# A change to a kernel

A Trainium2 kernel in Tile for eight cores. Each change is traced through the code before it is run; then its result is given, and at the end why.

## The inputs

From the reference program:

~~~python
kernel_name = 'mk_adj_preln_d1_adj_256_335a5b'
_drawn_inputs = setup_float32
def setup_float32(seed: int = 0):
    np.random.seed(seed)
    _w = jnp.asarray
    def _rec_inputs():
        import jax
        import jax.numpy as jnp
        _gk = jax.random.key(0)
        x = -0.000929 + 1 * jax.random.normal(jax.random.fold_in(_gk, 1), (8192, 256), jnp.float32)
        _a = jax.random.bernoulli(jax.random.fold_in(_gk, 2), 0.00390625, (8192, 8192))
        _a = jnp.logical_or(_a, jnp.eye(8192, dtype=bool))
        _af = _a.astype(jnp.float32)
        _af = _af * jax.random.uniform(jax.random.fold_in(_gk, 3), (8192, 8192), jnp.float32, 0.05, 1)
        adj = _af
        return x, adj
    x, adj = _rec_inputs()
    def _L0_gnn_setup():
        import jax, jax.numpy as jnp
        import numpy as np
        N = 4096
        IN = 256
        H = 8
        D = 32
        ALPHA = 0.2
        key = jax.random.key(0)
        ks = jax.random.split(key, 9)
        xav = lambda k, sh: jax.random.normal(k, sh, jnp.float32) * np.float32(np.sqrt(2.0 / (sh[0] + sh[-1])))
        return {'x': jax.random.normal(ks[0], (N, IN), jnp.float32), 'adj_matrix': jax.random.uniform(ks[1], (N, N), jnp.float32), 'W': xav(ks[2], (H * D, IN)), 'We': xav(ks[3], (H, 1)), 'be': jnp.zeros((H,), jnp.float32), 'a_src': xav(ks[4], (H, D)), 'a_dst': xav(ks[5], (H, D)), 'Wr': xav(ks[6], (H * D, IN)), 'br': jnp.zeros((H * D,), jnp.float32)}
    _L0_gnn_all = _L0_gnn_setup()
    _L0_gnn_in = {k: v for k, v in _L0_gnn_all.items() if k in ('W', 'We', 'be', 'a_src', 'a_dst', 'Wr', 'br', )}
    del _L0_gnn_all
    return {
        "x": x,
        "adj": adj,
        "L0_gnn_W": _L0_gnn_in["W"],
        "L0_gnn_We": _L0_gnn_in["We"],
        "L0_gnn_be": _L0_gnn_in["be"],
        "L0_gnn_a_src": _L0_gnn_in["a_src"],
        "L0_gnn_a_dst": _L0_gnn_in["a_dst"],
        "L0_gnn_Wr": _L0_gnn_in["Wr"],
        "L0_gnn_br": _L0_gnn_in["br"],
    }
def setup_float32(seed=0):
    import zlib
    import numpy as np
    out = dict(_drawn_inputs(seed))
    spreads = {'L0_gnn_be': (0.0, 0.8), 'L0_gnn_br': (0.0, 0.1)}
    factors = {'L0_gnn_We': 3.947, 'L0_gnn_a_src': 2.776}
    for name, (base, spread) in spreads.items():
        noise = np.random.default_rng([zlib.crc32(name.encode()), seed]).standard_normal(out[name].shape)
        drawn = base * np.exp(spread * noise) if base else spread * noise
        out[name] = jnp.asarray(drawn.astype(out[name].dtype))
    for name, factor in factors.items():
        out[name] = (out[name] * factor).astype(out[name].dtype)
    return out
def setup_inputs():
    return {k: jnp.asarray(v).astype(jnp.bfloat16) for k, v in setup_float32(0).items()}
~~~

## The kernel

This version passes the check below. Parts that the changes do not touch are left out, as marked.

~~~python
import collections
import contextlib
import concourse.bass as bass
from concourse import mybir
BF = mybir.dt.bfloat16
F16 = mybir.dt.float16
F32 = mybir.dt.float32
U32 = mybir.dt.uint32
ACT = mybir.ActivationFunctionType
ALU = mybir.AluOpType
AX = mybir.AxisListType
NCORE = 8
N = 8192
R = N // NCORE
NT = R // 128
F = 256
H = 8
D = 32
FH = F + H
TW = FH
PW = F + 2 * H
NP = 32
GQ = 4
HP = NP // GQ
KR = 36
KL = 40
L = 56
KO = L - KR
CG = KR - KO
NS = NP + KR
NFL = 64 + CG + 2
# ... lines 32 to 38 left out
def kernel(tc, ins, outs):
    nc = tc.nc
    x, adj = ins["x"], ins["adj"]
    W, We, be = ins["L0_gnn_W"], ins["L0_gnn_We"], ins["L0_gnn_be"]
    a_src, a_dst = ins["L0_gnn_a_src"], ins["L0_gnn_a_dst"]
    Wr, br = ins["L0_gnn_Wr"], ins["L0_gnn_br"]
    out = outs[0]
    groups = [list(range(NCORE))]
    table = nc.dram_tensor("node_table", [N, TW], BF)
    oall = nc.dram_tensor("out_all", [NT, NCORE, 128, F], BF)
    xrd = nc.dram_tensor("residual", [NT, 128, F], F32)
# ... lines 50 to 52 left out
    es = contextlib.ExitStack()
    with outer, es:
        cst = outer.enter_context(tc.sbuf_pool(name="cst", bufs=1))
        pad = es.enter_context(tc.sbuf_pool(name="pad", bufs=3))
        pc = es.enter_context(tc.sbuf_pool(name="pc", bufs=2))
        pO = es.enter_context(tc.sbuf_pool(name="pO", bufs=1))
        ET = mybir.EngineType
        with tc.manual_schedule(engines={ET.Pool}):
            ident = cst.tile([128, 128], BF, name="ident")
# ... lines 62 to 64 left out
            hmask = cst.tile([128, 2, H], BF, name="hmask")
# ... lines 66 to 70 left out
            pks = []
# ... lines 72 to 80 left out
        with tc.manual_schedule(engines={ET.Pool}):
            nc.gpsimd.tensor_copy(w_f[:], w_bf[:])
            nc.gpsimd.tensor_copy(id16[:], ident[:])
            for h in range(H):
                nc.gpsimd.tensor_scalar(wI[:, h, :], ident[:], w_f[:, h:h + 1], None, op0=ALU.mult)
        pcol_i = cst.tile([128, 2], mybir.dt.int32, name="pcol_i")
        nc.gpsimd.iota(pcol_i[:], pattern=[[1, 2]], base=0, channel_multiplier=8)
        pcol = cst.tile([128, 2], F32, name="pcol")
        nc.vector.tensor_copy(pcol[:], pcol_i[:])
        ones1 = cst.tile([1, 128], BF, name="ones1")
        nc.vector.memset(ones1[:], 1.0)
        onec = cst.tile([128, 1], BF, name="onec")
        nc.vector.memset(onec[:], 1.0)
        s_hl = cst.tile([128, NT, 2, H], BF, name="s_hl")
        T = cst.tile([128, NCORE, NT * TW], BF, name="T")
        pD = es.enter_context(tc.sbuf_pool(name="pD", bufs=4))
        early = contextlib.ExitStack()
        pE = early.enter_context(tc.sbuf_pool(name="pE", bufs=8))
        a_early = []
        def load(t, i, pool):
# ... lines 101 to 210 stand in the diff
            return a_in
# ... lines 212 to 223 stand in the diff
                pend.popleft()()
        def merge(t, cands):
            sl = pc.tile([128, NP + KL], F32, name="sl", bufs=8)
            res = pc.tile([128, 168], F32, name="res", bufs=1)
            lu = pc.tile([128, NP], U32, name="lu")
            lf = pc.tile([128, NP], F16, name="lf")
            c4 = cands[:].rearrange("p (a b) k -> p a b k", b=2)
            V = nc.vector
            do = pend.append
            do(lambda: V.tensor_tensor(res[:, 0:32], c4[:, :, 0, 0], c4[:, :, 1, 0], op=ALU.min))
# ... lines 234 to 240 stand in the diff
            def round_drop(r):
# ... lines 242 to 252 stand in the diff
                    if extra:
                        do(extra.pop(0))
                    do(round_drop(r))
            pend.extend(extra)
            if t % 2:
                do(lambda: V.tensor_copy(res[:, 0:KR], sl[:, NP:NS][:, ::-1]))
            do(lambda: V.tensor_tensor(fl[:, 64:65], fl[:, 64:65], sl[:, NP + KR:NP + KR + 1], op=ALU.max))
            if t % 2:
                do(lambda: V.tensor_copy(sl[:, NP:NS], res[:, 0:KR]))
            av = sl[:].bitcast(BF).rearrange("p (k two) -> p k two", two=2)[:, 0:NS, 1]
            lists[t] = (sl, av)
        def gather_rows(idx, n, name, bufs):
            gs = []
            for k0 in range(0, n, n // 2):
                g = pD.tile([128, n // 2, TW], BF, name=name, bufs=bufs)
                for k in range(n // 2):
                    nc.gpsimd.indirect_dma_start(
                        out=g[:, k, :], out_offset=None, in_=table[:, :],
                        in_offset=bass.IndirectOffsetOnAxis(ap=idx[:, k0 + k:k0 + k + 1], axis=0))
                gs.append(g)
            return gs
        def gather_own(idx):
            return gather_rows(idx, KO, "GO", 7)
        def gather_first(sl, av):
            ji = pc.tile([128, KR], U32, name="ji", bufs=8)
            nc.vector.tensor_scalar(ji[:], sl[:, NP:NS].bitcast(U32), 0x1FFF, None, op0=ALU.bitwise_and)
            jf = pc.tile([128, CG], F32, name="jf", bufs=4)
            nc.vector.scalar_tensor_tensor(jf[:], av[:, NP + KO:NS], 0.0, ji[:, KO:KR], op0=ALU.is_gt, op1=ALU.mult)
            return gather_own(ji), jf
        def gather_rest(slB, avB, avA, jfA):
            ji = pc.tile([128, KR], U32, name="ji", bufs=8)
            nc.vector.tensor_scalar(ji[:], slB[:, NP:NS].bitcast(U32), 0x1FFF, None, op0=ALU.bitwise_and)
            jf = pc.tile([128, CG], F32, name="jf", bufs=4)
            nc.vector.scalar_tensor_tensor(jf[:], avB[:, NP:NP + CG], 0.0, ji[:, 0:CG], op0=ALU.is_gt, op1=ALU.mult)
            nc.vector.tensor_tensor(jf[:], jf[:], jfA[:], op=ALU.add)
            idx = pc.tile([128, CG], U32, name="idx", bufs=4)
            nc.vector.tensor_scalar(idx[:], jf[:], float(N - 1), None, op0=ALU.min)
            ov = pc.tile([128, CG], F32, name="ov", bufs=1)
# ... lines 291 to 297 stand in the diff
                u = t // 2
                if t % 2 == 0:
                    g0, jfs[u] = gather_first(*lists[t])
                    gds[u] = [g0]
                else:
                    gds[u] += gather_rest(*lists[t], lists[t - 1][1], jfs[u])
# ... lines 304 to 317 stand in the diff
            mk = pc.tile([128, NS], BF, name="mk")
            nc.vector.tensor_scalar(mk[:], av, 0.0, -BIG, op0=ALU.is_le, op1=ALU.mult)
            zp = psZ.tile([128, 2, 512], F32, name="zp")
            for b, (k0, k1) in enumerate(SPLIT):
                n = k1 - k0
                zb = zp[:, b, 0:n * H].rearrange("p (k h) -> p k h", h=H)
                nc.tensor.matmul(zb, ident[:], mk[:, k0:k1].unsqueeze(2).to_broadcast([128, n, H]), start=True, stop=False)
                for q in range(2):
                    nc.tensor.matmul(zb, ident[:], s_hl[:, t, q, :].unsqueeze(1).to_broadcast([128, n, H]),
                                     start=False, stop=False)
                for h in range(H):
                    nc.tensor.matmul(zb[:, :, h], wI[:, h, :], av[:, k0:k1], start=False, stop=False)
            return zp
        def add_target(zp, run):
            g, n, z0 = run
            b = int(z0 >= NP)
            c0 = (z0 - SPLIT[b][0]) * H
            nc.tensor.matmul(zp[:, b, c0:c0 + n * H].rearrange("p (k h) -> p k h", h=H), id16[:],
                             g[:, 0:n, F:FH].bitcast(F16), start=False, stop=z0 + n == SPLIT[b][1])
        def onehot_masks(t, hf):
            n = 128 * NP // 2
            bc = pB.tile([128, n], F16, name="bc")
            nc.sync.dma_start(out=bc[:], in_=lbounce[t, hf * n:(hf + 1) * n].unsqueeze(0).to_broadcast([128, n]))
            oh = pB.tile([128, 2, n], BF, name="oh")
            for b in range(2):
                nc.vector.tensor_scalar(oh[:, b, :], bc[:], pcol[:, b:b + 1], None, op0=ALU.is_equal)
            return oh
        def onehot_rows(oh, g):
            G = pG.tile([128, HP, TW], BF, name="G")
            ohv = oh[:].rearrange("p b (g e s) -> p b g e s", g=GQ // 2, s=HP)
            for s2 in range(HP // 2):
                pg = psG.tile([128, 2, 512], F32, name="pg")
                for q in range(2):
                    s = 2 * s2 + q
                    for b in range(2):
                        blk = 2 * (g * HP + s) + b
                        nc.tensor.matmul(pg[:, q, 0:TW], ohv[:, b, g % (GQ // 2), :, s],
                                         T[:, blk // NT, (blk % NT) * TW:(blk % NT + 1) * TW],
                                         start=b == 0, stop=b == 1)
                nc.scalar.copy(G[:, 2 * s2:2 * s2 + 2, :], pg[:, :, 0:TW])
            return G
        def new_z():
            return pc.tile([128, NS, H], F32, name="z", bufs=1)
        def leaky(z, zp, b):
            k0, k1 = SPLIT[b]
            zb = zp[:, b, 0:(k1 - k0) * H].rearrange("p (k h) -> p k h", h=H)
            nc.vector.tensor_tensor(z[:, k0:k1, :], z[:, k0:k1, :], zb, op=ALU.max)
        def scaled(z, zp, b):
            k0, k1 = SPLIT[b]
            zb = zp[:, b, 0:(k1 - k0) * H].rearrange("p (k h) -> p k h", h=H)
            nc.scalar.activation(z[:, k0:k1, :], zb, ACT.Copy, scale=0.2)
        def exps(z):
            nm = pc.tile([128, H], F32, name="nm", bufs=3)
            nc.vector.tensor_reduce(nm[:], z[:].rearrange("p k h -> p h k"), axis=AX.X, op=ALU.max, negate=True)
            P2 = pc.tile([128, NS, H, 2], BF, name="P2")
            l2 = pc.tile([128, H], F32, name="l2", bufs=3)
            for h in range(H):
                nc.scalar.activation(P2[:, :, h, :], z[:, :, h].unsqueeze(2).to_broadcast([128, NS, 2]), ACT.Exp,
                                     bias=nm[:, h:h + 1], accum_out=l2[:, h:h + 1])
            return P2, l2
        def weigh(P2, acc, run, shared):
            g, n, z0 = run
            p2 = P2[:, z0:z0 + n, :, :]
            if not shared:
                dst = g
            else:
                dst = pM.tile([128, CG // 2, F], BF, name="M")
            v = lambda ap: ap[:, :, 0:F].rearrange("p k (h d two) -> p k h d two", h=H, two=2)
            nc.vector.tensor_tensor(v(dst[:]), v(g[:]), p2.unsqueeze(3).to_broadcast([128, n, H, D // 2, 2]), op=ALU.mult)
            for k in range(n):
                nc.tensor.matmul(acc[:], ident[:], dst[:, k, 0:F], start=z0 + k == 0, stop=z0 + k == NS - 1)
        def normalize(t, acc, xr, l2):
            rl = pc.tile([128, H], F32, name="rl")
            nc.vector.reciprocal(rl[:], l2[:])
            o1 = pO.tile([128, F], F32, name="o1")
            nc.vector.scalar_tensor_tensor(o1[:].rearrange("p (h d) -> p h d", h=H),
                                           acc[:].rearrange("p (h d) -> p h d", h=H), 2.0,
                                           rl[:].unsqueeze(2).to_broadcast([128, H, D]), op0=ALU.mult, op1=ALU.mult)
            ot = pO.tile([128, F], BF, name="ot", bufs=2)
            nc.vector.tensor_tensor(ot[:], o1[:], xr[:], op=ALU.add)
            with tc.collective(replica_groups=groups, shared_outs=[oall[t, :, :, :]], sems=1) as cc:
                (rv,) = cc.sems
                inc = cc.remote_dma_broadcast_einops(oall[t, :, :, :], ot[:], remote_sem=rv, repeat="R p f -> S R p f")
                cc.wait_inc(rv, inc, acquire=[oall[t, :, :, :]])
# ... lines 402 to 410 stand in the diff
        psG = es.enter_context(tc.psum_pool(name="psG", bufs=2))
        psA = es.enter_context(tc.psum_pool(name="psA", bufs=2))
        psZ = es.enter_context(tc.psum_pool(name="psZ", bufs=1))
        def first_rows(t):
            ohs = [onehot_masks(t, 0), onehot_masks(t, 1)]
# ... lines 416 to 551 stand in the diff
            with tc.sbuf_pool(name="again", bufs=1) as again, tc.psum_pool(name="agp", bufs=1) as agp:
                full = recount(tc, adj, fl, again)
                total2 = mark_sum(tc, mark(tc, full, groups, again), onec, again, agp)
                over2 = nc.values_load(total2[0:1, 0:1], min_val=0, max_val=1 << 20)
            with tc.If(over2 > 0):
                dense(tc, adj, out, T, ident, id16, wI, s_hl, xrd, groups)
def mark(tc, fl, groups, pool):
    nc = tc.nc
    fm = pool.tile([128, 1], F32, name="fm")
    nc.vector.tensor_reduce(fm[:], fl[:], axis=AX.X, op=ALU.max)
    fb = pool.tile([128, 16], BF, name="fb")
    nc.vector.tensor_scalar(fb[:], fm[:].to_broadcast([128, 16]), FMIN, None, op0=ALU.is_ge)
    fa = pool.tile([128, NCORE, 16], BF, name="fa")
    with tc.collective(replica_groups=groups, shared_outs=[fa[:]], sems=1) as cc:
        (rv,) = cc.sems
        inc = cc.remote_dma_broadcast_einops(fa[:], fb[:], remote_sem=rv, repeat="R p f -> S p R f")
        cc.wait_inc(rv, inc, acquire=[fa[:]])
    return fa
def mark_sum(tc, fa, onec, pool, psum):
    nc = tc.nc
    pf = psum.tile([128, 2, 512], F32, name="pg")
    nc.tensor.matmul(pf[0:1, 0, 0:NCORE], onec[:], fa[:, :, 0], start=True, stop=True)
    fs = pool.tile([1, 1], F32, name="fs")
    nc.vector.tensor_reduce(fs[:], pf[0:1, 0, 0:NCORE], axis=AX.X, op=ALU.add)
    fi = pool.tile([1, 1], mybir.dt.int32, name="fi")
    nc.vector.tensor_copy(fi[:], fs[:])
    return fi
# ... lines 579 to 591 left out
def dense(tc, adj, out, T, ident, id16, wI, s_hl, xrd, groups):
    nc = tc.nc
    sd = nc.dram_tensor("source_scores", [NT, 128, 2 * H], BF)
# ... lines 595 to 597 left out
    with tc.sbuf_pool(name="big", bufs=1) as big, tc.sbuf_pool(name="sm", bufs=2) as sm:
        with tc.psum_pool(name="dz", bufs=2) as dz, tc.psum_pool(name="dt", bufs=2) as dt, \
                tc.psum_pool(name="da", bufs=2) as da:
            with tc.For_i(0, NT, 1) as i:
                a = big.tile([128, N], BF, name="a")
                nc.sync.dma_start(out=a[:], in_=adj[bass.ds(i * 128, 128), :])
                st = sm.tile([128, 2, H], BF, name="st")
                nc.sync.dma_start(out=st[:], in_=sd[bass.ds(i, 1), :, :].rearrange("o p (q h) -> (o p) q h", q=2))
                xr = sm.tile([128, F], F32, name="xr")
# ... lines 607 to 610 left out
                for h in range(H):
                    z = big.tile([128, N], F32, name="z")
                    for c in range(N // 512):
                        cs = slice(c * 512, c * 512 + 512)
                        zp = dz.tile([128, 512], F32, name="zp")
# ... lines 616 to 633 left out
                    acc = da.tile([128, D], F32, name="acc")
                    for c in range(N // 512):
                        pt = dt.tile([128, 4, 128], BF, name="pt")
# ... lines 637 to 652 left out
        with tc.collective(replica_groups=groups, shared_outs=[rall[:, :, :]], sems=1) as cc:
            (rv,) = cc.sems
            inc = cc.remote_dma_broadcast_einops(rall[:, :, :], every[:].rearrange("p t f -> p (t f)"), remote_sem=rv,
                                                 repeat="R p f -> S R p f")
            cc.wait_inc(rv, inc, acquire=[rall[:, :, :]])
# ... lines 658 to 660 left out
~~~

## The check

Each version is built for the chip and then run in the instruction-level simulator with its race detector on. The run must end, and the outputs must be finite and agree with the reference within bounds. A version can fail by a data race, a semaphore race, a deadlock, NaN or inf, wrong values, a read of memory that it has not written, or a refusal by the build. The simulator fills memory that was never written with NaN and refuses most reads of bytes that still belong to an earlier tile. Tile gives a tile its slot at its first write; tiles of one tag take their slots in the order in which the code first writes them, while other ready work may be reordered; a deadlock over slots is found when the kernel is built.

## Change 1, to the kernel above

~~~diff
--- before.py
+++ after.py
@@ -101,110 +101,9 @@
             a_in = pool.tile([128, 2048], BF, name="a_in")
             nc.sync.dma_start(out=a_in[:], in_=adjv[:, t, i * 2048:(i + 1) * 2048])
             return a_in
-        with tc.sbuf_pool(name="pa", bufs=1) as pa, tc.sbuf_pool(name="pa2", bufs=3) as pa2, \
-                tc.psum_pool(name="ppa", bufs=2) as ppa:
-            tb = pa.tile([128, NT, TW], BF, name="tb")
-            xs = pa.tile([128, NT, F], BF, name="xs")
-            xv = x[:, :].rearrange("(t p) f -> p t f", p=128)
-            nc.sync.dma_start(out=xs[:, 0:4, :], in_=xv[:, 0:4, :])
-            nc.sync.dma_start(out=xs[:, 4:8, :], in_=xv[:, 4:8, :])
-            af = pa.tile([128, 2, 2], BF, name="af")
-            nc.scalar.dma_start(out=af[:, 0, :], in_=a_dst[:, :].rearrange("(c q) d -> (q d) c", c=2))
-            nc.scalar.dma_start(out=af[:, 1, :], in_=a_src[:, :].rearrange("(c q) d -> (q d) c", c=2))
-            w_nat = pa.tile([128, 2, F], BF, name="w_nat")
-            nc.sync.dma_start(out=w_nat[:], in_=W[:, :].rearrange("(c p) k -> p c k", p=128))
-            brow = pa.tile([1, PW + F], BF, name="brow")
-            nc.vector.memset(brow[:], 0.0)
-            nc.scalar.dma_start(out=brow[:, FH:PW], in_=be[:].unsqueeze(0))
-            nc.scalar.dma_start(out=brow[:, PW:PW + F], in_=br[:].unsqueeze(0))
-            wr_nat = pa.tile([128, 2, F], BF, name="wr_nat")
-            nc.scalar.dma_start(out=wr_nat[:], in_=Wr[:, :].rearrange("(c p) k -> p c k", p=128))
-            a_early = [load(i // 4, i % 4, pE) for i in range(8)]
-            ablk = pa.tile([128, 2, 2, H], BF, name="ablk")
-            for j in range(2):
-                nc.vector.tensor_tensor(ablk[:, :, j, :], hmask[:], af[:, j, :].unsqueeze(2).to_broadcast([128, 2, H]),
-                                        op=ALU.mult)
-            mv = pa.tile([128, NT, 2], F32, name="mv")
-            sd = pa.tile([128, NT], F32, name="sd")
-            rs = pa.tile([128, NT], F32, name="rs")
-            nb = pa.tile([128, NT], F32, name="nb")
-            for q in range(2):
-                qs = slice(4 * q, 4 * q + 4)
-                for t in range(4 * q, 4 * q + 4):
-                    st = pa2.tile([128, 6], F32, name="st")
-                    nc.vector.bn_stats(st[:], xs[:, t, :])
-                    nc.vector.bn_aggr(mv[:, t, :], st[:])
-                nc.vector.tensor_scalar(sd[:, qs], mv[:, qs, 1], 1e-5, None, op0=ALU.add)
-                nc.scalar.activation(sd[:, qs], sd[:, qs], ACT.Sqrt)
-                nc.vector.reciprocal(rs[:, qs], sd[:, qs])
-                nc.vector.scalar_tensor_tensor(nb[:, qs], mv[:, qs, 0], -1.0, rs[:, qs], op0=ALU.mult, op1=ALU.mult)
-            wT = pa.tile([128, 2, PW + F], BF, name="wT")
-            def weights(src, off):
-                for kc in range(2):
-                    pt = ppa.tile([128, 2, 128], BF, name="pt")
-                    for oc in range(2):
-                        nc.tensor.transpose(pt[:, oc, :], src[:, oc, kc * 128:(kc + 1) * 128], ident[:])
-                    nc.vector.tensor_copy(wT[:, kc, off:off + F], pt[:].rearrange("p c k -> p (c k)"))
-                    if off == 0:
-                        pw = ppa.tile([128, 2 * H], F32, name="pw", bufs=1)
-                        for oc in range(2):
-                            nc.tensor.matmul(pw[:], w_nat[:, oc, kc * 128:(kc + 1) * 128],
-                                             ablk[:, oc, :, :].rearrange("p j h -> p (j h)"),
-                                             start=oc == 0, stop=oc == 1)
-                        nc.vector.tensor_copy(wT[:, kc, F:F + 2 * H], pw[:])
-            weights(w_nat, 0)
-            yT = pa.tile([128, NT, 2, 128], BF, name="yT")
-            tabv = table[:, :].rearrange("(r p t) c -> r p t c", r=NCORE, p=128)
-            HT = NT // 2
-            incs = []
-            with tc.collective(replica_groups=groups, shared_outs=[table[:, :]], sems=1) as cc:
-                (rv,) = cc.sems
-                for t in range(NT):
-                    y = pa2.tile([128, F], BF, name="y")
-                    nc.vector.tensor_scalar(y[:], xs[:, t, :], rs[:, t:t + 1], nb[:, t:t + 1], op0=ALU.mult, op1=ALU.add)
-                    pt2 = ppa.tile([128, 2, 128], BF, name="pt")
-                    for kc in range(2):
-                        nc.tensor.transpose(pt2[:, kc, :], y[:, kc * 128:(kc + 1) * 128], ident[:])
-                    nc.vector.tensor_scalar(yT[:, t, :, :], pt2[:], 0.0, None, op0=ALU.max)
-                    ph = ppa.tile([128, F], F32, name="ph")
-                    psc = ppa.tile([128, 2 * H], F32, name="psc", bufs=1)
-                    for kc in range(2):
-                        nc.tensor.matmul(ph[:], yT[:, t, kc, :], wT[:, kc, 0:F], start=kc == 0, stop=kc == 1)
-                    for kc in range(2):
-                        nc.tensor.matmul(psc[:], yT[:, t, kc, :], wT[:, kc, F:PW], start=kc == 0, stop=False)
-                    nc.tensor.matmul(psc[:], ones1[:], brow[:, F:PW], start=False, stop=True)
-                    nc.scalar.copy(tb[:, t, 0:F], ph[:])
-                    nc.vector.tensor_scalar(tb[:, t, F:FH].bitcast(F16), psc[:, 0:H], -6.0e4, 6.0e4,
-                                            op0=ALU.max, op1=ALU.min)
-                    nc.vector.tensor_copy(s_hl[:, t, 0, :], psc[:, H:2 * H])
-                    nc.vector.tensor_tensor(s_hl[:, t, 1, :], psc[:, H:2 * H], s_hl[:, t, 0, :], op=ALU.subtract)
-                    if t % HT == HT - 1:
-                        incs.append(cc.remote_dma_broadcast_einops(
-                            tabv[:, :, t + 1 - HT:t + 1, :].rearrange("r p t c -> r p (t c)"),
-                            tb[:, t + 1 - HT:t + 1, :].rearrange("p t c -> p (t c)"),
-                            remote_sem=rv, repeat="R p f -> S R p f"))
-                cc.wait_inc(rv, sum(incs), acquire=[table[:, :]])
-            weights(wr_nat, PW)
-            xq = pa.tile([128, NT, F], F32, name="xq")
-            a_next = [pad.tile([128, 1024], BF, name="a_pc") for _ in range(3)]
-            for t in range(NT):
-                pr = ppa.tile([128, F], F32, name="pr")
-                for kc in range(2):
-                    nc.tensor.matmul(pr[:], yT[:, t, kc, :], wT[:, kc, PW:PW + F], start=kc == 0, stop=False)
-                nc.tensor.matmul(pr[:], ident[:], xs[:, t, :], start=False, stop=False)
-                nc.tensor.matmul(pr[:], ones1[:], brow[:, PW:PW + F], start=False, stop=True)
-                nc.scalar.copy(xq[:, t, :], pr[:])
-            nc.gpsimd.dma_start(out=xrd[:, :, :].rearrange("t p f -> p t f"), in_=xq[:])
-            for a_in in a_next:
-                nc.scalar.copy(a_in[:, 0:1], xq[:, NT - 1, 0:1])
+        lists, gds, jfs, a_next = {}, {}, {}, []
         fl = cst.tile([128, NFL], F32, name="fl")
         nc.gpsimd.memset(fl[:], 0.0)
-        def pack(i, a_in, pieces=1):
-            hi = pks[i // 2][:].bitcast(BF).rearrange("p (c two) -> p c two", two=2)[:, :, 1]
-            w = 2048 // pieces
-            for c0 in range(0, 2048, w):
-                h0 = (i % 2) * 2048 + c0
-                nc.scalar.activation(hi[:, h0:h0 + w], a_in[:, c0:c0 + w], ACT.Relu)
         def load_piece(t, c):
             a_in = a_next.pop(0) if a_next else pad.tile([128, 1024], BF, name="a_pc")
             nc.sync.dma_start(out=a_in[:], in_=adjv[:, t, c * 1024:(c + 1) * 1024])
@@ -212,12 +111,10 @@
         def pack_piece(c, a_in):
             hi = pks[c // 4][:].bitcast(BF).rearrange("p (c two) -> p c two", two=2)[:, :, 1]
             c0 = (c % 4) * 1024
-            nc.scalar.activation(hi[:, c0:c0 + 1024], a_in[:], ACT.Relu)
-        def top(i, cands):
-            pkf = pks[i // 2][:].bitcast(F32)
-            for s in range(16):
-                c0 = ((i % 2) * 16 + s) * 128
-                nc.vector.max(cands[:, i * 16 + s, :], pkf[:, c0:c0 + 128])
+            nc.scalar.activation(hi[:, c0:c0 + 1024], a_in, ACT.Relu)
+        def top(s, cands):
+            c0 = s % 32 * 128
+            nc.vector.max(cands[:, s, :], pks[s // 32][:].bitcast(F32)[:, c0:c0 + 128])
         pend = collections.deque()
         def fill(n):
             for _ in range(min(n, len(pend))):
@@ -234,7 +131,7 @@
             do(lambda: V.tensor_copy(res[:, 32:160].rearrange("p (k s) -> p k s", k=2),
                                      cands[:].rearrange("p s k -> p k s")[:, 1:3, :]))
             do(lambda: V.max(res[:, 160:168], cands[:, :, 3:8]))
-            do(lambda: V.tensor_tensor(fl[:, NFL - 1:NFL], fl[:, NFL - 1:NFL], res[:, 167:168], op=ALU.max))
+            do(lambda: V.tensor_tensor(fl[:, 0:64], fl[:, 0:64], cands[:, :, 7], op=ALU.max))
             do(lambda: V.tensor_tensor(sl[:, 0:NP], c4[:, :, 0, 0], c4[:, :, 1, 0], op=ALU.max))
             def round_max(r):
                 return lambda: V.max(sl[:, NP + 8 * r:NP + 8 * r + 8], res[:])
@@ -242,11 +139,11 @@
                 return lambda: V.match_replace(res[:], sl[:, NP + 8 * r:NP + 8 * r + 8], res[:], 0.0)
             extra = [
                 lambda: V.tensor_scalar(lu[:], sl[:, 0:NP].bitcast(U32), 0x3F9, None, op0=ALU.bitwise_and),
-                lambda: V.tensor_tensor(fl[:, 0:64], fl[:, 0:64], cands[:, :, 7], op=ALU.max),
                 lambda: V.tensor_copy(lf[:], lu[:]),
                 lambda: nc.scalar.dma_start(out=lbounce[t, :].rearrange("(g p s) -> p g s", g=GQ, p=128),
                                             in_=lf[:].rearrange("p (g s) -> p g s", g=GQ)),
             ]
+            do(lambda: V.tensor_tensor(fl[:, NFL - 1:NFL], fl[:, NFL - 1:NFL], res[:, 167:168], op=ALU.max))
             for r in range(KL // 8):
                 do(round_max(r))
                 if r < KL // 8 - 1:
@@ -291,7 +188,6 @@
             nc.vector.scalar_tensor_tensor(ov[:], avA[:, NP + KO:NS], 0.0, avB[:, NP:NP + CG], op0=ALU.is_gt, op1=ALU.mult)
             nc.vector.tensor_tensor(fl[:, 65:65 + CG], fl[:, 65:65 + CG], ov[:], op=ALU.max)
             return [gather_rows(idx, CG, "GS", 4), gather_own(ji[:, CG:KR])]
-        lists, gds, jfs = {}, {}, {}
         def finish_prep(t, cands):
             merge(t, cands)
             def gathers():
@@ -304,14 +200,158 @@
             pend.append(gathers)
         def new_cands():
             return pc.tile([128, 64, 8], F32, name="cands", bufs=1)
-        def prep(t):
-            cands = new_cands()
-            for i in range(4):
-                pack(i, a_early[4 * t + i], 2)
-                top(i, cands)
-            with tc.high_priority() if t == 0 else contextlib.nullcontext():
-                finish_prep(t, cands)
-                fill(len(pend))
+        ms = es.enter_context(tc.manual_schedule(engines={ET.DVE, ET.Activation, ET.PE}))
+        with tc.sbuf_pool(name="pa", bufs=1) as pa, tc.sbuf_pool(name="pa2", bufs=3) as pa2, \
+                tc.psum_pool(name="ppa", bufs=2) as ppa:
+            tb = pa.tile([128, NT, TW], BF, name="tb")
+            xs = pa.tile([128, NT, F], BF, name="xs")
+            xv = x[:, :].rearrange("(t p) f -> p t f", p=128)
+            nc.sync.dma_start(out=xs[:, 0:4, :], in_=xv[:, 0:4, :])
+            nc.sync.dma_start(out=xs[:, 4:8, :], in_=xv[:, 4:8, :])
+            af = pa.tile([128, 2, 2], BF, name="af")
+            nc.scalar.dma_start(out=af[:, 0, :], in_=a_dst[:, :].rearrange("(c q) d -> (q d) c", c=2))
+            nc.scalar.dma_start(out=af[:, 1, :], in_=a_src[:, :].rearrange("(c q) d -> (q d) c", c=2))
+            w_nat = pa.tile([128, 2, F], BF, name="w_nat")
+            nc.sync.dma_start(out=w_nat[:], in_=W[:, :].rearrange("(c p) k -> p c k", p=128))
+            brow = pa.tile([1, PW + F], BF, name="brow")
+            nc.vector.memset(brow[:], 0.0)
+            nc.scalar.dma_start(out=brow[:, FH:PW], in_=be[:].unsqueeze(0))
+            nc.scalar.dma_start(out=brow[:, PW:PW + F], in_=br[:].unsqueeze(0))
+            wr_nat = pa.tile([128, 2, F], BF, name="wr_nat")
+            nc.scalar.dma_start(out=wr_nat[:], in_=Wr[:, :].rearrange("(c p) k -> p c k", p=128))
+            a_early = [load(i // 4, i % 4, pE) for i in range(8)]
+            ablk = pa.tile([128, 2, 2, H], BF, name="ablk")
+            for j in range(2):
+                nc.vector.tensor_tensor(ablk[:, :, j, :], hmask[:], af[:, j, :].unsqueeze(2).to_broadcast([128, 2, H]),
+                                        op=ALU.mult)
+            mv = pa.tile([128, NT, 2], F32, name="mv")
+            sd = pa.tile([128, NT], F32, name="sd")
+            rs = pa.tile([128, NT], F32, name="rs")
+            nb = pa.tile([128, NT], F32, name="nb")
+            def stats(t):
+                st = pa2.tile([128, 6], F32, name="st")
+                nc.vector.bn_stats(st[:], xs[:, t, :])
+                nc.vector.bn_aggr(mv[:, t, :], st[:])
+            def deviation(qs):
+                nc.vector.tensor_scalar(sd[:, qs], mv[:, qs, 1], 1e-5, None, op0=ALU.add)
+                nc.scalar.activation(sd[:, qs], sd[:, qs], ACT.Sqrt)
+            def scales(qs):
+                nc.vector.reciprocal(rs[:, qs], sd[:, qs])
+                nc.vector.scalar_tensor_tensor(nb[:, qs], mv[:, qs, 0], -1.0, rs[:, qs], op0=ALU.mult, op1=ALU.mult)
+            wT = pa.tile([128, 2, PW + F], BF, name="wT")
+            def weights(src, off):
+                for kc in range(2):
+                    pt = ppa.tile([128, 2, 128], BF, name="pt")
+                    for oc in range(2):
+                        nc.tensor.transpose(pt[:, oc, :], src[:, oc, kc * 128:(kc + 1) * 128], ident[:])
+                    nc.vector.tensor_copy(wT[:, kc, off:off + F], pt[:].rearrange("p c k -> p (c k)"))
+                    if off == 0:
+                        pw = ppa.tile([128, 2 * H], F32, name="psc")
+                        for oc in range(2):
+                            nc.tensor.matmul(pw[:], w_nat[:, oc, kc * 128:(kc + 1) * 128],
+                                             ablk[:, oc, :, :].rearrange("p j h -> p (j h)"),
+                                             start=oc == 0, stop=oc == 1)
+                        nc.vector.tensor_copy(wT[:, kc, F:F + 2 * H], pw[:])
+            yT = pa.tile([128, NT, 2, 128], BF, name="yT")
+            tabv = table[:, :].rearrange("(r p t) c -> r p t c", r=NCORE, p=128)
+            HT = NT // 2
+            incs, pts, phs = [], {}, {}
+            pieces = collections.deque((t, c) for t in range(2) for c in range(8))
+            early_cands = new_cands()
+            segs = collections.deque(range(64))
+            def early_pack():
+                if pieces:
+                    t, c = pieces.popleft()
+                    pack_piece(c, a_early[4 * t + c // 2][:, c % 2 * 1024:c % 2 * 1024 + 1024])
+            def early_top(n):
+                for _ in range(min(n, len(segs))):
+                    top(segs.popleft(), early_cands)
+            def scaled_rows(t):
+                y = pa2.tile([128, F], BF, name="y")
+                nc.vector.tensor_scalar(y[:], xs[:, t, :], rs[:, t:t + 1], nb[:, t:t + 1], op0=ALU.mult, op1=ALU.add)
+                pts[t] = ppa.tile([128, 2, 128], BF, name="pt")
+                for kc in range(2):
+                    nc.tensor.transpose(pts[t][:, kc, :], y[:, kc * 128:(kc + 1) * 128], ident[:])
+            def project(t):
+                nc.vector.tensor_scalar(yT[:, t, :, :], pts.pop(t)[:], 0.0, None, op0=ALU.max)
+                ph = ppa.tile([128, F], F32, name="ph")
+                psc = ppa.tile([128, 2 * H], F32, name="psc")
+                phs[t] = ph, psc
+                for kc in range(2):
+                    nc.tensor.matmul(ph[:], yT[:, t, kc, :], wT[:, kc, 0:F], start=kc == 0, stop=kc == 1)
+                for kc in range(2):
+                    nc.tensor.matmul(psc[:], yT[:, t, kc, :], wT[:, kc, F:PW], start=kc == 0, stop=False)
+                nc.tensor.matmul(psc[:], ones1[:], brow[:, F:PW], start=False, stop=True)
+            def rows_out(t):
+                ph, psc = phs.pop(t)
+                nc.scalar.copy(tb[:, t, 0:F], ph[:])
+                nc.vector.tensor_scalar(tb[:, t, F:FH].bitcast(F16), psc[:, 0:H], -6.0e4, 6.0e4, op0=ALU.max, op1=ALU.min)
+                nc.vector.tensor_copy(s_hl[:, t, 0, :], psc[:, H:2 * H])
+                nc.vector.tensor_tensor(s_hl[:, t, 1, :], psc[:, H:2 * H], s_hl[:, t, 0, :], op=ALU.subtract)
+                if t % HT == HT - 1:
+                    incs.append(cc.remote_dma_broadcast_einops(
+                        tabv[:, :, t + 1 - HT:t + 1, :].rearrange("r p t c -> r p (t c)"),
+                        tb[:, t + 1 - HT:t + 1, :].rearrange("p t c -> p (t c)"),
+                        remote_sem=rv, repeat="R p f -> S R p f"))
+            lo, hi = slice(0, 4), slice(4, 8)
+            for t in range(4):
+                stats(t)
+            deviation(lo)
+            for t in range(4, 8):
+                stats(t)
+            deviation(hi)
+            weights(w_nat, 0)
+            scales(lo)
+            scales(hi)
+            scaled_rows(0)
+            scaled_rows(1)
+            early_pack()
+            with tc.collective(replica_groups=groups, shared_outs=[table[:, :]], sems=1) as cc:
+                (rv,) = cc.sems
+                for t in range(NT):
+                    project(t)
+                    if t + 2 < NT:
+                        scaled_rows(t + 2)
+                    early_top(1)
+                    if t > 0:
+                        rows_out(t - 1)
+                    early_top(2)
+                    early_pack()
+                rows_out(NT - 1)
+                cc.wait_inc(rv, sum(incs), acquire=[table[:, :]])
+            early_top(2)
+            weights(wr_nat, PW)
+            xq = pa.tile([128, NT, F], F32, name="xq")
+            a_next += [pad.tile([128, 1024], BF, name="a_pc") for _ in range(3)]
+            for t in range(NT):
+                pr = ppa.tile([128, F], F32, name="ph")
+                for kc in range(2):
+                    nc.tensor.matmul(pr[:], yT[:, t, kc, :], wT[:, kc, PW:PW + F], start=kc == 0, stop=False)
+                nc.tensor.matmul(pr[:], ident[:], xs[:, t, :], start=False, stop=False)
+                nc.tensor.matmul(pr[:], ones1[:], brow[:, PW:PW + F], start=False, stop=True)
+                nc.scalar.copy(xq[:, t, :], pr[:])
+            nc.scalar.dma_start(out=xrd[:, :, :].rearrange("t p f -> p t f"), in_=xq[:])
+            for a_in in a_next:
+                nc.scalar.copy(a_in[:, 0:1], xq[:, NT - 1, 0:1])
+        early_top(64)
+        finish_prep(0, early_cands)
+        for _ in range(4):
+            early_pack()
+        fill(5)
+        early_cands = new_cands()
+        segs += range(64)
+        while pend:
+            fill(1)
+            early_top(1)
+            if len(segs) % 8 == 0:
+                early_pack()
+        while segs:
+            early_top(1)
+            if len(segs) % 8 == 0:
+                early_pack()
+        finish_prep(1, early_cands)
+        fill(5)
+        early.close()
         SPLIT = ((0, NP), (NP, NS))
         def score0(t):
             av = lists[t][1]
@@ -402,9 +442,6 @@
         def store(t):
             nc.sync.dma_start(out=out[:, :].rearrange("(r t p) f -> t r p f", r=NCORE, p=128)[t, :, :, :],
                               in_=oall[t, :, :, :])
-        prep(0)
-        prep(1)
-        early.close()
         pG = es.enter_context(tc.sbuf_pool(name="pG", bufs=7))
         pM = es.enter_context(tc.sbuf_pool(name="pM", bufs=2))
         pB = es.enter_context(tc.sbuf_pool(name="pB", bufs=2))
@@ -416,136 +453,137 @@
             return [onehot_rows(ohs[g * 2 // GQ], g) for g in range(GQ)]
         def load_T(r):
             nc.sync.dma_start(out=T[:, r, :], in_=table[r * R:(r + 1) * R, :].rearrange("(p t) c -> p (t c)", p=128))
-        with tc.manual_schedule(engines={ET.DVE, ET.Activation, ET.PE}):
-            todo = [(t, i) for t in range(2, NT) for i in range(4)]
-            loads = collections.deque()
-            state = {"load": 0, "pack": 0, "top": 0}
-            def next_load():
-                k = state["load"]
-                if k < 2 * len(todo):
-                    loads.append(load_piece(todo[k // 2][0], k % 8))
-                    state["load"] += 1
-            def next_pack():
-                k = state["pack"]
-                if k < 2 * len(todo):
-                    pack_piece(k % 8, loads.popleft())
-                    state["pack"] += 1
-                    next_load()
-            def next_top():
-                k = state["top"]
-                if k < len(todo):
-                    t, i = todo[k]
-                    if i == 0:
-                        fill(6)
-                        state["cands"] = new_cands()
-                    top(i, state["cands"])
-                    state["top"] += 1
-                    next_pack()
-                    next_pack()
-                    if i == 3:
-                        finish_prep(t, state["cands"])
-            for _ in range(3):
+        todo = [(t, i) for t in range(2, NT) for i in range(4)]
+        loads = collections.deque()
+        state = {"load": 0, "pack": 0, "top": 0}
+        def next_load():
+            k = state["load"]
+            if k < 2 * len(todo):
+                loads.append(load_piece(todo[k // 2][0], k % 8))
+                state["load"] += 1
+        def next_pack():
+            k = state["pack"]
+            if k < 2 * len(todo):
+                pack_piece(k % 8, loads.popleft()[:])
+                state["pack"] += 1
                 next_load()
-            for i in range(6):
+        def next_top():
+            k = state["top"]
+            if k < len(todo):
+                t, i = todo[k]
+                if i == 0:
+                    fill(5)
+                    state["cands"] = new_cands()
+                for q in range(16):
+                    top(16 * i + q, state["cands"])
+                    fill(1)
+                state["top"] += 1
                 next_pack()
-                load_T(i)
-            load_T(6)
-            load_T(7)
-            for i in range(4):
+                next_pack()
+                if i == 3:
+                    finish_prep(t, state["cands"])
+        for _ in range(3):
+            next_load()
+        for i in range(6):
+            next_pack()
+            load_T(i)
+        load_T(6)
+        load_T(7)
+        for i in range(4):
+            next_top()
+        fill(len(pend))
+        zp = score0(0)
+        Gs = first_rows(0)
+        for i in range(4):
+            next_top()
+        fill(len(pend))
+        own = ((KO // 2, KO // 2, CG // 2, CG // 2), (CG // 2, CG // 2, KO // 2, KO // 2))
+        def slots(t, G):
+            far = gds[t // 2][t % 2] + gds[t // 2][t % 2 + 1]
+            return [(g, HP, HP * i) for i, g in enumerate(G)] + [(g, n, NP + z0) for g, n, z0 in zip(far, own[t % 2], (0, own[t % 2][0], 2 * own[t % 2][0], KR - own[t % 2][3]))]
+        runs = slots(0, Gs)
+        for run in runs:
+            add_target(zp, run)
+        z = new_z()
+        for b in range(2):
+            scaled(z, zp, b)
+            leaky(z, zp, b)
+        P2, l2 = exps(z)
+        zp = score0(1)
+        prev = None
+        quota = [4, 4, 3, 3, 2, 0, 0, 0]
+        for t in range(NT):
+            more, last = quota[t] > 0, t == NT - 1
+            xr = pO.tile([128, F], F32, name="xr", bufs=2)
+            nc.sync.dma_start(out=xr[:], in_=xrd[t, :, :])
+            if t > 1:
+                store(t - 2)
+            acc = psA.tile([128, F], F32, name="acc")
+            apart = [t % 2 == 0 and i >= GQ + 2 for i in range(len(runs))]
+            if not last:
+                ohs = [onehot_masks(t + 1, 0), onehot_masks(t + 1, 1)]
+                nG = [onehot_rows(ohs[g * 2 // GQ], g) for g in range(GQ - 1)]
+            tops = quota[t]
+            if tops > 0:
                 next_top()
+            fill(2)
+            weigh(P2, acc, runs[0], apart[0])
+            if not last:
+                nG.append(onehot_rows(ohs[1], GQ - 1))
+                nruns = slots(t + 1, nG)
+            fill(2)
+            weigh(P2, acc, runs[1], apart[1])
+            fill(2)
+            if prev is not None:
+                normalize(*prev)
+            if tops > 1:
+                next_top()
+            fill(2)
+            weigh(P2, acc, runs[2], apart[2])
+            if not last:
+                for run in nruns[:GQ]:
+                    add_target(zp, run)
+            fill(2)
+            weigh(P2, acc, runs[3], apart[3])
+            fill(2)
+            if not last:
+                nz = new_z()
+                scaled(nz, zp, 0)
+                for run in nruns[GQ:]:
+                    add_target(zp, run)
+                scaled(nz, zp, 1)
+            if tops > 2:
+                next_top()
+            fill(2)
+            if tops > 3:
+                next_top()
+            fill(2)
+            weigh(P2, acc, runs[4], apart[4])
+            fill(2)
+            weigh(P2, acc, runs[5], apart[5])
+            if not last:
+                leaky(nz, zp, 0)
+                fill(1)
+                leaky(nz, zp, 1)
+                fill(1)
+            prev = (t, acc, xr, l2)
+            nP = None if last else exps(nz)
+            fill(2)
+            weigh(P2, acc, runs[6], apart[6])
+            fill(2)
+            weigh(P2, acc, runs[7], apart[7])
+            if not last:
+                runs, (P2, l2) = nruns, nP
             fill(len(pend))
-            zp = score0(0)
-            Gs = first_rows(0)
-            for i in range(4):
-                next_top()
-            fill(len(pend))
-            own = ((KO // 2, KO // 2, CG // 2, CG // 2), (CG // 2, CG // 2, KO // 2, KO // 2))
-            def slots(t, G):
-                far = gds[t // 2][t % 2] + gds[t // 2][t % 2 + 1]
-                return [(g, HP, HP * i) for i, g in enumerate(G)] + [(g, n, NP + z0) for g, n, z0 in zip(far, own[t % 2], (0, own[t % 2][0], 2 * own[t % 2][0], KR - own[t % 2][3]))]
-            runs = slots(0, Gs)
-            for run in runs:
-                add_target(zp, run)
-            z = new_z()
-            for b in range(2):
-                scaled(z, zp, b)
-                leaky(z, zp, b)
-            P2, l2 = exps(z)
-            zp = score0(1)
-            prev = None
-            quota = [4, 4, 3, 3, 2, 0, 0, 0]
-            for t in range(NT):
-                more, last = quota[t] > 0, t == NT - 1
-                xr = pO.tile([128, F], F32, name="xr", bufs=2)
-                nc.sync.dma_start(out=xr[:], in_=xrd[t, :, :])
-                if t > 1:
-                    store(t - 2)
-                acc = psA.tile([128, F], F32, name="acc")
-                apart = [t % 2 == 0 and i >= GQ + 2 for i in range(len(runs))]
-                if not last:
-                    ohs = [onehot_masks(t + 1, 0), onehot_masks(t + 1, 1)]
-                    nG = [onehot_rows(ohs[g * 2 // GQ], g) for g in range(GQ - 1)]
-                tops = quota[t]
-                if tops > 0:
-                    next_top()
-                fill(2)
-                weigh(P2, acc, runs[0], apart[0])
-                if not last:
-                    nG.append(onehot_rows(ohs[1], GQ - 1))
-                    nruns = slots(t + 1, nG)
-                fill(2)
-                weigh(P2, acc, runs[1], apart[1])
-                fill(2)
-                if prev is not None:
-                    normalize(*prev)
-                if tops > 1:
-                    next_top()
-                fill(2)
-                weigh(P2, acc, runs[2], apart[2])
-                if not last:
-                    for run in nruns[:GQ]:
-                        add_target(zp, run)
-                fill(2)
-                weigh(P2, acc, runs[3], apart[3])
-                fill(2)
-                if not last:
-                    nz = new_z()
-                    scaled(nz, zp, 0)
-                    for run in nruns[GQ:]:
-                        add_target(zp, run)
-                    scaled(nz, zp, 1)
-                if tops > 2:
-                    next_top()
-                fill(2)
-                if tops > 3:
-                    next_top()
-                fill(2)
-                weigh(P2, acc, runs[4], apart[4])
-                fill(2)
-                weigh(P2, acc, runs[5], apart[5])
-                if not last:
-                    leaky(nz, zp, 0)
-                    fill(1)
-                    leaky(nz, zp, 1)
-                    fill(1)
-                prev = (t, acc, xr, l2)
-                nP = None if last else exps(nz)
-                fill(2)
-                weigh(P2, acc, runs[6], apart[6])
-                fill(2)
-                weigh(P2, acc, runs[7], apart[7])
-                if not last:
-                    runs, (P2, l2) = nruns, nP
-                fill(len(pend))
-                if t == 4:
-                    marks = mark(tc, fl, groups, cst)
-                if t == 6:
-                    total = mark_sum(tc, marks, onec, cst, psG)
-                if t + 2 < NT:
-                    zp = score0(t + 2)
-            normalize(*prev)
-            store(NT - 2)
-            store(NT - 1)
+            if t == 4:
+                marks = mark(tc, fl, groups, cst)
+            if t == 6:
+                total = mark_sum(tc, marks, onec, cst, psG)
+            if t + 2 < NT:
+                zp = score0(t + 2)
+        normalize(*prev)
+        store(NT - 2)
+        store(NT - 1)
         es.close()
         over = nc.values_load(total[0:1, 0:1], min_val=0, max_val=1 << 20)
         with tc.If(over > 0):
~~~

### Trace

1. Hunks in the diff's order.
 - Hunk 1: the `pa`/`pa2`/`ppa` block moves down. `lists`, `gds`, `jfs` and `a_next` are created early, and `pack` goes.
 - Hunk 2: `pack_piece` takes a ready slice, and `top` now handles one 128-column segment (`pks`, `cands`).
 - Hunk 3: in `merge`, the `fl[:, 0:64]` update moves ahead of the rounds and the `NFL - 1` update to just before round 0.
 - Hunk 4: the old dict line and `prep` go. `ms` puts DVE, Activation and PE under manual order from the prologue on. The prologue is rewritten with `early_pack`/`early_top`; tags `pr`→`ph` and `pw`→`psc`, with `psc` at 2 buffers; the `xrd` store moves to the scalar queue.
 - Hunk 5: `prep(0)`, `prep(1)` and the late `early.close()` go.
 - Hunk 6: the main body is dedented; `next_top` does 16 segments with a `fill(1)` each, and `fill(6)` becomes `fill(5)`.

2. Names first. `early_pack` calls `pack_piece`, `early_top` calls `top`, and both are defined above. `finish_prep`, `new_cands` and `load_piece` precede their uses. `rows_out` closes over `cc` and `rv`, which the `with tc.collective` binds before the first call at t=1. `a_next += [...]` and `segs += range(64)` sit in the kernel's own scope and extend the same objects the closures see. `lo, hi` does not disturb `hi` in `pack_piece`, which is local. `SPLIT` is first needed in `score0`, which is called later.

3. Does any segment get scanned before it is packed? Piece c covers 1024 columns, segments 8c to 8c+7. One `early_pack()` precedes the loop, giving piece 0. Trip t=0 scans 0,1,2 and then packs piece 1. Trip 1 scans 3,4,5 and packs piece 2. Trip 2 scans 6,7,8; segment 8 needs piece 1, which is there. Trip 7 scans 21,22,23, and piece 2 covers those. `early_top(2)` takes 24 and 25, then `early_top(64)` takes 26 to 63, when all eight pieces are in. It closes.

4. Does a pack of tile 1 overwrite an unscanned segment of tile 0? Trip 7 pops the ninth entry, (1, 0), which overwrites segments 0 to 7, scanned by trip 2. The four packs after `finish_prep(0, ...)` are pieces 1 to 4 of tile 1, after all 64 scans. Tile 1 then has segments 0 to 39 ready; pops leave 56, 48 and 40 after 8, 16 and 24 scans, where pieces 5, 6 and 7 are packed. Segment 40 comes after 40 scans. All 16 entries are used before `early.close()`.

5. Main-body packs: six pieces of tile 2 follow all scans of tile 1. `next_top` i=0 reads pieces 0 and 1, then packs 6 and 7; i=1 then packs pieces 0 and 1 of tile 3, over segments 0 to 15 already scanned. Indices match: `s % 32 * 128` with `pks[s // 32]`, and `c % 4` with `pks[c // 4]`.

6. `cands` has one buffer. Could its new first write stand ahead of a reader of the old tile on DVE, a slot deadlock? The readers queued by `merge` are the min, the copy, the `V.max`, the `fl[:, 0:64]` max and the `sl` max: exactly five, and none is left in `extra`. `fill(5)` emits all of them before `early_top(1)` writes the second tile. After `finish_prep(1)`, `fill(5)` does so again.
 In `next_top`, do stale items sit ahead of those five? A tile's queue is six head items, five rounds, four drops, three extras, one to three tail copies and `gathers`, about 22; 64 calls of `fill(1)` come before the next `finish_prep`. The front of the queue therefore belongs to the newest tile.

7. Order inside `merge`: `res[:, 167:168]` is read before round 0, so no `match_replace` has touched it. The three extras are popped at drops 0, 1 and 2; `lu` reads `sl[:, 0:NP]`, written by item five. Values are unchanged.

8. PSUM: `ppa` holds `pt`, `psc` and `ph` at two banks each, 6 of 8. After it closes, `psG` takes 4, `psA` 2 and `psZ` 2, which is 8.
 Under fixed order, can PE wait for a reader placed behind it? `scaled_rows(t + 2)` takes the `pt` slot of t, whose relu in `project(t)` is earlier. `project(t)` takes the `ph`/`psc` slots of t-2, emptied by `rows_out(t - 2)` in trip t-1. For t=0 and 1 `psc` replaces the two `pw` tiles, copied in `weights`. `pr` at t=0 needs `ph` of row 6, copied in trip 7. No reader trails its overwriter.

9. Other waits on the ordered engines. The Sqrt for `lo` follows its DVE add, and `scales` comes later. `y` has three buffers and its reader is the transpose in the same call. The scalar `xrd` store stands after the eight copies of `xq`; it is F32 to F32, so HWDGE may issue it, as the Trainium skill's page on DMA ties casts, not plain copies, to GpSimd. The later `xr` loads read `xrd`, a tracked DRAM dependency. The `lbounce` store waits on `lf`, earlier on DVE. Each wait points backwards in program order.

10. Gathers now come sooner inside `next_top`. GO has 7 slots with two tiles per t. The eighth (t=3) needs a tile freed by `weigh` at t=0, run 4; the tenth (t=4) one freed at t=1, run 6. Only Pool would stand blocked: the DVE steps to those `weigh` calls need `gds` of earlier tiles only, and loads go through sync. For t=6 the 14th tile needs number 7, freed at iteration 3, run 6, and nothing on DVE, ACT or PE before it waits for gather 6. If Pool also issues the broadcasts, `ot` has two slots, and broadcast 0 clears Pool during iteration 1, ahead of `normalize(2)`. No ring is formed.

11. Pools: `pE` is closed after its last pack is issued, before `pG`, `pM` and `pB` open. `es.close()` now leaves the pools opened inside `ms` first and `ms` after them; the nesting is proper, and `values_load` follows. How the builder treats pools within a manual order is not printed, though `pa` and the late pools nest cleanly.

12. Weighing: the riskiest new access is the second `cands` tile's first write in its single slot, closed by `fill(5)` and the moved `fl[:, 0:64]` line. The next is the tile-1 packs over `pks`, closed by the counts in steps 3 and 4. No fault was met, so a pass is forecast, with a residual doubt about the wide manual order.

Verdict before the run: it passes the check (chance of passing: 83 in 100).

### Result

The version passed the check.

## Why change 1 passed

A near version deadlocked:

~~~text
concourse.bass_interp.DeadlockException: Deadlock detected!
Tile pt_250 (needed by I-251, InstMatmult from kernel.py::246) is waiting for a slot of tag 'pt' (without tag= or offset=, a tile's tag is its name) of pool 'ppa' (bufs=2); all of that tag's slots are held by pt_234, pt_247.
If the tiles on a line above must be live at the same time, raise bufs= for their tag or give some of them another tag.
Core 0, ins I-252, InstMatmult from kernel.py::246 deadlocked waiting for instruction I-251, InstMatmult from kernel.py::246 to start in instruction I-252
[cut]
~~~

From that version to this one:

~~~diff
--- before.py
+++ after.py
@@ -298,14 +298,12 @@
                 stats(t)
             deviation(lo)
-            stats(4)
-            stats(5)
+            for t in range(4, 8):
+                stats(t)
+            deviation(hi)
+            weights(w_nat, 0)
             scales(lo)
+            scales(hi)
             scaled_rows(0)
-            stats(6)
-            stats(7)
-            deviation(hi)
             scaled_rows(1)
-            weights(w_nat, 0)
-            scales(hi)
             early_pack()
             with tc.collective(replica_groups=groups, shared_outs=[table[:, :]], sems=1) as cc:
~~~

The place most easily broken is tag `pt` in pool `ppa`, opened with `bufs=2` under the new manual order of DVE, Activation and PE. `weights` and `scaled_rows` both draw from it. A `pt` from `weights` is drained at once by its `nc.vector.tensor_copy(wT[:, kc, off:off + F], ...)`. One from `scaled_rows(t)` is held until `project(t)` runs the relu into `yT`.

In the near version `scaled_rows(0)` and `scaled_rows(1)` came before `weights(w_nat, 0)`. Both slots were then held, by the tiles that the message names `pt_234` and `pt_247`, and the first transpose of `weights` needed `pt_250`. The release of row 0 stood in `project(0)`, behind the copy in `weights` on DVE, and that copy waits for the blocked transpose. The message gives the held slots, and the order of the code gives the ring: "all of that tag's slots are held by pt_234, pt_247".

Here `weights(w_nat, 0)` stands before `scaled_rows(0)`. Its two tiles are copied out first, the two rows then take the slots, and `project(t)` precedes `scaled_rows(t + 2)`. `weights(wr_nat, PW)` comes after `project(7)`, when both slots have their readers issued. The slot rule comes from the message, the order from the code.

On a chip. No chip run of this version is shown, and a pass in the simulator leaves that open.

The trace in hindsight. Step 8 decided it: PSUM readers stand ahead of the tiles that reuse their slots. It checked `pt` only between `scaled_rows` and `project`. The handover from `weights(w_nat, 0)` to `scaled_rows(0)`, which the near version reversed, was left to "No reader trails its overwriter", true here but not walked through for `weights`. Step 1 only numbers six hunks where the diff prints eight. Step 6's single `cands` slot and step 10's GO slots are settled for the build and simulator by the pass. Step 10's clause on Pool issuing the broadcasts was a guess, and step 11's on the builder's handling of pools rested on nothing printed; the pass settles the latter for this nesting.

To carry over. When a prologue is put under manual engine order, list every helper that shares a pool tag and check that, with all slots held, the release of one of the held tiles does not depend on the next tile's first write, by data or by standing behind it in the fixed order of the engines.
